# Attention phase: splitting of K, Q and V shared between the Scalar and GpSimd engines, softmax scaling shared between GpSimd and Vector, and a new step order on four engines

A Trainium2 kernel in raw Bass, reviewed for correctness before it was run.

## The reference

~~~python
import numpy as np
import jax
import jax.numpy as jnp
def _softmax(x, axis=-1):
    return jax.nn.softmax(x, axis=axis)
def _gelu(x):
    return jax.nn.gelu(x, approximate=True)
def _silu(x):
    return jax.nn.silu(x)
def _sigmoid(x):
    return jax.nn.sigmoid(x)
def _layernorm(x, axis=-1, eps=1e-05):
    m = jnp.mean(x, axis=axis, keepdims=True)
    v = jnp.var(x, axis=axis, keepdims=True)
    return (x - m) / jnp.sqrt(v + eps)
def _scatter_add(tgt, idx, src, axis=0):
    return tgt.at[idx].add(src)
def _segment_sum(src, seg, n):
    return jax.ops.segment_sum(src, seg, n)
kernel_name = 'mk_xattn_ffn_d1_seqx_r4_076a68'
def setup_inputs(seed: int=0):
    np.random.seed(seed)
    _w = jnp.asarray
    def _rec_inputs():
        import jax
        import jax.numpy as jnp
        _rk = jax.random.key(seed)
        x = -0.0005207 + 1.001 * jax.random.normal(jax.random.fold_in(_rk, 1), (4, 512, 1024), jnp.float32)
        _lenS = 512 - jax.random.randint(jax.random.fold_in(_rk, 7), (4,), 0, max(1, 512 // 4) + 1, jnp.int32)
        _lenS2 = 64 - jax.random.randint(jax.random.fold_in(_rk, 8), (4,), 0, max(1, 64 // 4) + 1, jnp.int32)
        _ctx_4096P = jax.random.normal(jax.random.fold_in(_rk, 11), (4, 16, 1024), jnp.float32)
        _ctx_4096c = jax.random.dirichlet(jax.random.fold_in(_rk, 511), 0.3 * jnp.ones((16,), jnp.float32), (4, 64))
        _ctx_4096t = jnp.einsum('bsk,bkd->bsd', _ctx_4096c, _ctx_4096P)
        _ctx_4096t = _ctx_4096t * jax.lax.rsqrt(jnp.mean(jnp.square(_ctx_4096t)) + 1e-12) * 0.953939
        ctx_4096 = -0.00010331 + 0.999899 * (_ctx_4096t + 0.3 * jax.random.normal(jax.random.fold_in(_rk, 611), (4, 64, 1024), jnp.float32))
        return (x, ctx_4096)
    x, ctx_4096 = _rec_inputs()
    def _L0_xattn_setup():
        import jax, jax.numpy as jnp
        import numpy as np
        B, Q, D = (8, 64, 1024)
        CTX = 1024
        H, KV, HD = (16, 4, 96)
        G = H // KV
        key = jax.random.key(seed)
        ks = jax.random.split(key, 6)
        s = 0.02
        return {'latents': jax.random.normal(ks[0], (B, Q, D), jnp.float32), 'context': jax.random.normal(ks[1], (B, CTX, D), jnp.float32), 'Wq': jax.random.normal(ks[2], (H * HD, D), jnp.float32) * s, 'Wk': jax.random.normal(ks[3], (KV * HD, D), jnp.float32) * s, 'Wv': jax.random.normal(ks[4], (KV * HD, D), jnp.float32) * s, 'Wo': jax.random.normal(ks[5], (D, H * HD), jnp.float32) * s}
    _L0_xattn_all = _L0_xattn_setup()
    _L0_xattn_in = {k: v for k, v in _L0_xattn_all.items() if k in ('Wq', 'Wk', 'Wv', 'Wo')}
    del _L0_xattn_all
    def _L0_ffn_setup():
        import jax, jax.numpy as jnp
        import numpy as np
        HID, INT, LAT, NE, K = (1024, 2048, 512, 8, 2)
        LN_EPS = 1e-05
        def _layernorm(x, gamma, beta):
            mu = jnp.mean(x, axis=-1, keepdims=True)
            var = jnp.var(x, axis=-1, keepdims=True)
            return (x - mu) * jax.lax.rsqrt(var + LN_EPS) * gamma + beta
        key = jax.random.key(seed)
        ks = jax.random.split(key, 8)
        s = lambda d: 1.0 / np.sqrt(d)
        return {'hidden_states': jax.random.normal(ks[0], (4, 512, HID), jnp.float32), 'gate_w': jax.random.normal(ks[1], (HID, NE), jnp.float32) * s(HID), 'up_w': jax.random.normal(ks[2], (HID, INT), jnp.float32) * s(HID), 'down_w': jax.random.normal(ks[3], (INT, HID), jnp.float32) * s(INT), 'fc1_w': jax.random.normal(ks[4], (HID, LAT), jnp.float32) * s(HID), 'fc2_w': jax.random.normal(ks[5], (LAT, HID), jnp.float32) * s(LAT), 'expert_w': jax.random.normal(ks[6], (LAT, LAT), jnp.float32), 'ln_gamma': jnp.ones((HID,), jnp.float32), 'ln_beta': jnp.zeros((HID,), jnp.float32)}
    _L0_ffn_all = _L0_ffn_setup()
    _L0_ffn_in = {k: v for k, v in _L0_ffn_all.items() if k in ('gate_w', 'up_w', 'down_w', 'fc1_w', 'fc2_w', 'expert_w', 'ln_gamma', 'ln_beta')}
    del _L0_ffn_all
    return {'x': x, 'ctx_4096': ctx_4096, 'L0_xattn_Wq': _L0_xattn_in['Wq'], 'L0_xattn_Wk': _L0_xattn_in['Wk'], 'L0_xattn_Wv': _L0_xattn_in['Wv'], 'L0_xattn_Wo': _L0_xattn_in['Wo'], 'L0_ffn_gate_w': _L0_ffn_in['gate_w'], 'L0_ffn_up_w': _L0_ffn_in['up_w'], 'L0_ffn_down_w': _L0_ffn_in['down_w'], 'L0_ffn_fc1_w': _L0_ffn_in['fc1_w'], 'L0_ffn_fc2_w': _L0_ffn_in['fc2_w'], 'L0_ffn_expert_w': _L0_ffn_in['expert_w'], 'L0_ffn_ln_gamma': _L0_ffn_in['ln_gamma'], 'L0_ffn_ln_beta': _L0_ffn_in['ln_beta']}
def reference(x, ctx_4096, L0_xattn_Wq, L0_xattn_Wk, L0_xattn_Wv, L0_xattn_Wo, L0_ffn_gate_w, L0_ffn_up_w, L0_ffn_down_w, L0_ffn_fc1_w, L0_ffn_fc2_w, L0_ffn_expert_w, L0_ffn_ln_gamma, L0_ffn_ln_beta):
    import jax
    import jax.numpy as jnp
    def _L0_xattn_ref(latents, context, Wq, Wk, Wv, Wo):
        import jax, jax.numpy as jnp
        import numpy as np
        B, Q, D = (8, 64, 1024)
        CTX = 1024
        H, KV, HD = (16, 4, 96)
        G = H // KV
        b, q_len, _ = latents.shape
        hidden = jnp.concatenate([context, latents], axis=1)
        s_len = hidden.shape[1]
        q = (latents @ Wq.T).reshape(b, q_len, H, HD)
        k = (hidden @ Wk.T).reshape(b, s_len, KV, HD)
        v = (hidden @ Wv.T).reshape(b, s_len, KV, HD)
        q = q.transpose(0, 2, 1, 3).reshape(b, KV, G, q_len, HD)
        k = k.transpose(0, 2, 1, 3)
        v = v.transpose(0, 2, 1, 3)
        scale = 1.0 / jnp.sqrt(jnp.asarray(HD, q.dtype))
        scores = jnp.einsum('bkgqd,bksd->bkgqs', q, k) * scale
        attn = jax.nn.softmax(scores.astype(jnp.float32), axis=-1).astype(q.dtype)
        out = jnp.einsum('bkgqs,bksd->bkgqd', attn, v)
        out = out.reshape(b, H, q_len, HD).transpose(0, 2, 1, 3).reshape(b, q_len, H * HD)
        return out @ Wo.T
    def _L0_ffn_ref(hidden_states, gate_w, up_w, down_w, fc1_w, fc2_w, expert_w, ln_gamma, ln_beta):
        import jax, jax.numpy as jnp
        import numpy as np
        HID, INT, LAT, NE, K = (1024, 2048, 512, 8, 2)
        LN_EPS = 1e-05
        def _layernorm(x, gamma, beta):
            mu = jnp.mean(x, axis=-1, keepdims=True)
            var = jnp.var(x, axis=-1, keepdims=True)
            return (x - mu) * jax.lax.rsqrt(var + LN_EPS) * gamma + beta
        logits = jnp.einsum('bsh,he->bse', hidden_states, gate_w)
        routing_weights, selected_experts = jax.lax.top_k(logits, K)
        h = jax.nn.relu(jnp.einsum('bsh,hi->bsi', hidden_states, up_w)) ** 2
        shared_out = jnp.einsum('bsi,ih->bsh', h, down_w)
        x_latent = jnp.einsum('bsh,hl->bsl', hidden_states, fc1_w)
        expert_out = jnp.einsum('bsl,lm->bsm', x_latent, expert_w)
        moe_out = expert_out * jnp.sum(routing_weights, axis=-1, keepdims=True)
        routed_out = jnp.einsum('bsl,lh->bsh', moe_out, fc2_w)
        return _layernorm(shared_out + routed_out, ln_gamma, ln_beta)
    x = x + _L0_xattn_ref(_layernorm(x, axis=-1), ctx_4096, L0_xattn_Wq, L0_xattn_Wk, L0_xattn_Wv, L0_xattn_Wo)
    x = x + _L0_ffn_ref(_layernorm(x, axis=-1), L0_ffn_gate_w, L0_ffn_up_w, L0_ffn_down_w, L0_ffn_fc1_w, L0_ffn_fc2_w, L0_ffn_expert_w, L0_ffn_ln_gamma, L0_ffn_ln_beta)
    return x
_drawn_inputs = setup_inputs
def setup_inputs(seed=0):
    import zlib
    import numpy as np
    out = dict(_drawn_inputs(seed))
    spreads = {'L0_ffn_ln_gamma': (1.0, 0.2), 'L0_ffn_ln_beta': (0.0, 0.1)}
    factors = {'L0_xattn_Wq': 3.514, 'L0_xattn_Wk': 3.568}
    for name, (base, spread) in spreads.items():
        noise = np.random.default_rng([zlib.crc32(name.encode()), seed]).standard_normal(out[name].shape)
        drawn = base * np.exp(spread * noise) if base else spread * noise
        out[name] = jnp.asarray(drawn.astype(out[name].dtype))
    for name, factor in factors.items():
        out[name] = (out[name] * factor).astype(out[name].dtype)
    return out
~~~

## The kernel before

This version passed the check below.

Parts that the change does not touch are left out, as marked.

~~~python
import concourse.bass as bass
from concourse import mybir
from contextlib import ExitStack
def xattn_ffn_kernel(nc, x, ctx, wqkv, wo, gate_w, up_w, down_w, fc1_w, fc2_w, expert_w, gamma, beta, out):
    f32 = mybir.dt.float32
    f32r = mybir.dt.float32r
    ALU = mybir.AluOpType
    ACT = mybir.ActivationFunctionType
    AX = mybir.AxisListType
    P = 128
    B, S, D = x.shape
    C = ctx.shape[1]
    T = S + C
    HD = 96
    E = wo.shape[1]
    H = E // HD
    KVE = (wqkv.shape[0] - E) // 2
    KV = KVE // HD
    G = H // KV
    F = up_w.shape[1]
    L = fc1_w.shape[1]
    NE = gate_w.shape[1]
    EPS = 1e-5
    SCALE = float(HD) ** -0.5
    DK = D // P
    ST = S // P
    NT = T // P + 1
    QC, KC = E // P, KVE // P
    FC, LC = F // P, L // P
    NB = S
    assert D == 1024 and S == 512 and C == 64 and NT == 5 and KC == 3 and QC == 12 and G == 4
    def dram(name, shape):
        return nc.dram_tensor(name, shape, f32, kind="Internal").ap()
# ... lines 34 to 43 left out
    with es:
        SLOT = 2 * D
        MM = es.enter_context(nc.sbuf_tensor("operands", [P, 22 * SLOT + 1024], f32r))
        SF = es.enter_context(nc.sbuf_tensor("staging", [P, 6656], f32))
        ident = es.enter_context(nc.sbuf_tensor("ident", [P, P], f32))
        sm = es.enter_context(nc.sbuf_tensor("small", [P, 320], f32))
        PS = es.enter_context(nc.psum_tensor("psum", [P, 8, NB], f32))
        def mmf(a, n, p=P, p0=0):
            return MM[p0:p0 + p, a:a + n]
        def raw(ap):
            return ap.bitcast(f32)
        def slot_hi(s):
# ... lines 56 to 61 left out
        GW = mmf(22 * SLOT, DK * 2 * NE).rearrange("p (k e) -> p k e", k=DK)
# ... lines 63 to 73 left out
        def sem(name, credit=0):
            s = es.enter_context(nc.semaphore(name))
            sems[name] = (s, credit)
            return name
        def ge(e, name, v):
            s, c = sems[name]
            e.wait_ge(s, v + c)
        def hold(e, name, v):
            ge(e, name, v)
            e.sem_inc(idle, 1)
        def inc(ins, name, n=1):
            ins.then_inc(sems[name][0], n)
        idle = es.enter_context(nc.semaphore("idle"))
        def parts3(e, o, lh, ll, rh, rl, first, last):
            e.matmul(o, lh, rh, start=first, stop=False)
            e.matmul(o, lh, rl, start=False, stop=False)
# ... lines 90 to 127 left out
        LN_CHAIN = 18
        def norm_z(tag, xn, last_free):
# ... lines 130 to 140 left out
            def dve_norm(e, b):
                n = [0]
                def link(ins, last=True):
                    n[0] += 1
                    inc(ins, ch)
# ... lines 146 to 174 left out
            def act_hi(e, b, k):
                ge(e, zt, b * DK + k + 1)
                if k < DK - 1:
                    ge(e, fr, (b - 1) * (DK - 1) + k + 1)
                else:
                    last_free(e, b)
                inc(e.activation(zhi[:, k, :], PS[:, 6 + k % 2, :], ACT.Copy), zh)
            def dve_lo(e, b, k):
                ge(e, zh, b * DK + k + 1)
                inc(e.tensor_tensor(zlo[:, k, :], PS[:, 6 + k % 2, :], raw(zhi[:, k, :]), ALU.subtract), zl)
            return load, dve_norm, act_sqrt, pe_t, act_hi, dve_lo, zl, fr, zt
        def mm_groups(e, b, groups, lo_sem, pe_t, wait_bank, slot_of, done, slot_ready=None, after_group=None, free=None):
            for g, chunks in enumerate(groups):
                wait_bank(g)
                for k in range(DK):
                    if g == 0:
# ... lines 191 to 193 left out
                        ge(e, lo_sem, b * DK + k + 1)
                    for c, ch in enumerate(chunks):
                        if k == 0 and slot_ready:
                            slot_ready(ch)
                        s = slot_of(ch)
                        wh, wl = slot_hi(s)[:, k * P:(k + 1) * P], slot_lo(s)[:, k * P:(k + 1) * P]
                        m = parts3(e, PS[:, 3 * (g % 2) + c, :], wh, wl, zhi[:, k, :], zlo[:, k, :], k == 0, k == DK - 1)
                        if k == DK - 1:
                            inc(m, done)
                    if free and g == len(groups) - 1 and k < DK - 1:
                        inc(m, free)
                    if g == 0 and k + 2 < DK:
                        pe_t(e, b, k + 2)
                if after_group:
# ... lines 208 to 242 left out
        def fold_act(e):
            ge(e, f_ld[LC], 16)
            for t in range(LC + 1):
                if t == 1:
                    ge(e, f_t, 1)
                    inc(e.activation(exT[0], PS[:, 0:LC, :], ACT.Copy), f_xhi)
                c = t - 1 if t > 1 else t
                if t != 1:
                    ge(e, f_ld[c], 16)
                    inc(e.activation(f2[0][:, c, :], f2_raw[:, c * D:(c + 1) * D], ACT.Copy), f_hi)
        def fold_evac(e):
            ge(e, f_mm, 1)
            ge(e, f_lo, LC)
            inc(e.activation(fold_out, PS[:, :, :].rearrange("p b n -> p (b n)"), ACT.Copy), f_ev)
        def fold_dve(e):
            for t in range(LC):
                ge(e, f_hi, t + 1)
                inc(e.tensor_tensor(f2[1][:, t, :], f2_raw[:, t * D:(t + 1) * D], raw(f2[0][:, t, :]), ALU.subtract), f_lo)
                if t == 0:
                    ge(e, f_xhi, 1)
                    inc(e.tensor_tensor(exT[1], PS[:, 0:LC, :], raw(exT[0]), ALU.subtract), f_xlo)
        XN = SF[:, 0:ST * D].rearrange("p (t d) -> p t d", t=ST)
        wa_sp, wa_pe, wa_act, wa_dve, wa_lo, wa_tr = weight_prep(
            "wqkv", QC + 2 * KC, lambda j: wqkv[bass.ds(j * P, P), :], 0, 0)
        n_wa = QC + 2 * KC
        BC = B * C
        ctx_raw = SF[:, 4 * D:6 * D].rearrange("p (t d) -> p t d", t=2)
        cT = [mmf(Z0 + i * DK * BC, DK * BC).rearrange("p (k s) -> p k s", k=DK) for i in range(2)]
        STG = 4 * D
        stage = [SF[:, STG + c * NB:STG + (c + 1) * NB] for c in range(3)]
        vstage = [SF[:, STG + 3 * NB + t * KVE:STG + 3 * NB + (t + 1) * KVE] for t in range(2)]
        c_ld, c_t, c_hi, c_lo, c_mm, c_ev, c_st = (sem(f"ctx_{n}") for n in
                                                   ("load", "transposed", "hi", "lo", "product", "staged", "stored"))
        v_w = [MM[:, 15 * SLOT:18 * SLOT].rearrange("p (c h k e) -> p h k c e", c=KC, h=2, k=DK)[:, i] for i in range(2)]
        v_rows = v_d.rearrange("(q s) d -> q s d", s=T)
# ... lines 278 to 300 left out
        def ctx_act(e):
            ge(e, c_t, 1)
            flat = PS[:, 0:4, :].rearrange("p b n -> p (b n)")
            inc(e.activation(mmf(Z0, DK * BC), flat, ACT.Copy), c_hi)
            a_sqrt(e, 0)
            for c in range(KC):
                ge(e, c_mm, c + 1)
                inc(e.activation(stage[c][:, 0:BC], PS[:, 4 + c, 0:BC], ACT.Copy), c_ev)
            for t in range(2):
                ge(e, c_mm, KC + t + 1)
                inc(e.activation(vstage[t], PS[:, t, 0:KVE], ACT.Copy), c_ev)
            for c in range(KC):
                ge(e, c_ev, KC + 2)
                inc(e.dma_start(k_b[c * P:(c + 1) * P, :, S:T], stage[c][:, 0:BC].rearrange("p (b s) -> p b s", b=B)), c_st, 16)
            for t in range(2):
                for h in range(2):
                    inc(e.dma_start(v_rows[(2 * t + h) * KV:(2 * t + h + 1) * KV, S:T, :].rearrange("h s d -> s h d"),
                                    vstage[t][h * C:(h + 1) * C, :].rearrange("p (h d) -> p h d", d=HD)), c_st, 16)
            ge(e, c_st, 16 * (KC + 4))
        def ctx_dve(e):
            ge(e, c_hi, 1)
            inc(e.tensor_tensor(mmf(Z0 + DK * BC, DK * BC), PS[:, 0:4, :].rearrange("p b n -> p (b n)"),
                                raw(mmf(Z0, DK * BC)), ALU.subtract), c_lo)
        a_acc = sem("a_product", 1)
        a_ev = sem("a_staged", 1)
        a_st = [sem(f"a_stored{c}", 16) for c in range(3)]
        a_vst = [sem(f"a_vstored{t}", 16) for t in range(2)]
        A_GROUPS = [[QC, QC + 1, QC + 2]] + [[3 * g, 3 * g + 1, 3 * g + 2] for g in range(QC // 3)]
        NQK = QC + KC
        A_EV = NQK + ST
        a_load, a_norm, a_sqrt, a_pet, a_hi, a_lo, a_zl, a_fr, a_zt = norm_z(
            "a", XN, lambda e, b: ge(e, a_acc, b * A_EV))
        def a_sp(e):
            hold(e, wa_tr, n_wa)
            with e.Fori(0, B) as b:
                a_load(e, x_r, b)
        def a_pe(e):
            ge(e, c_ev, KC + 2)
            with e.Fori(0, B) as b:
                def wait_bank(g):
                    ge(e, a_ev, b * A_EV + (3 * (g - 1) if g >= 2 else 0))
                mm_groups(e, b, A_GROUPS, a_zl, a_pet, wait_bank, lambda ch: ch, a_acc)
                for g in range(2):
                    ge(e, a_ev, b * A_EV + 3 * (len(A_GROUPS) - 1 + g))
                    for k in range(DK):
                        for c in range(2):
# ... lines 347 to 350 left out
                            if k == DK - 1:
                                inc(m, a_acc)
                        if g == 1 and k < DK - 1:
                            inc(m, a_fr)
        def a_act(e):
            def body(b, last):
                for k in range(DK):
                    a_hi(e, b, k)
                for g, chunks in enumerate(A_GROUPS):
                    for c, ch in enumerate(chunks):
                        n = 3 * g + c
                        ge(e, a_acc, b * A_EV + n + 1)
                        ge(e, a_st[c], b * (16 * len(A_GROUPS)) + 16 * g)
                        inc(e.activation(stage[c], PS[:, 3 * (g % 2) + c, :], ACT.Copy, scale=SCALE if ch < QC else 1.0), a_ev)
                        ge(e, a_ev, b * A_EV + n + 1)
                        if ch < QC:
                            dst = q_d[bass.ds(b * E + ch * P, P), :]
                        else:
                            dst = k_d[bass.ds(b * KVE + (ch - QC) * P, P), 0:S]
                        inc(e.dma_start(dst, stage[c]), a_st[c], 16)
                    if g == 2 and not last:
                        a_sqrt(e, b + 1)
                for t in range(ST):
                    n = NQK + t
                    g, c = t // 2, t % 2
                    ge(e, a_acc, b * A_EV + n + 1)
                    ge(e, a_vst[c], b * (16 * (ST // 2)) + 16 * g)
                    inc(e.activation(vstage[c], PS[:, 3 * ((g + 1) % 2) + c, 0:KVE], ACT.Copy), a_ev)
                    ge(e, a_ev, b * A_EV + n + 1)
                    dst = v_rows[bass.ds(b * KV, KV), t * P:(t + 1) * P, :].rearrange("h s d -> s h d")
                    inc(e.dma_start(dst, vstage[c].rearrange("p (h d) -> p h d", d=HD)), a_vst[c], 16)
            with e.Fori(0, B - 1) as b:
                body(b, False)
            body(B - 1, True)
        def a_dve(e):
            with e.Fori(0, B) as b:
                a_norm(e, b)
                for k in range(DK):
                    a_lo(e, b, k)
        def a_stored(e):
            for c in range(3):
                ge(e, a_st[c], 16 * B * len(A_GROUPS))
            for t in range(2):
                ge(e, a_vst[t], 16 * B * (ST // 2))
        WO0 = 6
        wo_v = wo.rearrange("(i p) e -> p i e", p=P)
        wb_sp, wb_pe, wb_act, wb_dve, wb_lo, wb_tr = weight_prep(
            "wo", QC, lambda j: wo_v[:, :, bass.ds(j * P, P)], WO0, 0)
        NG = B * KV
        NH = NG * G
        KB, VB, PB, QB = 0, 4 * T, 4608, Z0
        VW = HD
        kp = [[mmf(KB + p * 2 * T + i * T, T, HD) for i in range(2)] for p in range(2)]
        vp = [[mmf(VB + (2 * p + i) * NT * VW, NT * VW).rearrange("p (j d) -> p j d", j=NT) for i in range(2)] for p in range(2)]
        qp = [[mmf(QB + (2 * p + i) * G * S, G * S, HD) for i in range(2)] for p in range(2)]
        pt = [[mmf(PB + (2 * j + i) * S, S) for i in range(2)] for j in range(NT)]
        assert VB + 4 * NT * VW <= PB and PB + 2 * NT * S <= WO0 * SLOT
        pu = [[SF[:, (hp * ST + u) * T:(hp * ST + u + 1) * T] for u in range(ST)] for hp in range(2)]
        OS0 = 2 * ST * T
        os_ = [SF[0:HD, OS0 + r * S:OS0 + (r + 1) * S] for r in range(2)]
        su = [PS[:, 2 * i:2 * i + 2, :].rearrange("p b n -> p (b n)") for i in range(2)]
        TB = [4, 5, 6, 4, 5]
        b_ld = [sem(f"b_loaded{p}") for p in range(2)]
        b_sp, b_S, b_T = sem("b_split"), sem("b_scores"), sem("b_transposed", 10)
        b_mx, b_ex, b_hi, b_lo = sem("b_max"), sem("b_exp", 2), sem("b_hi"), sem("b_lo", 5)
        b_pv, b_oe = sem("b_pv", 4), sem("b_o_left", 1)
        b_rc, b_nm = sem("b_recip"), sem("b_normalised")
        b_os = [sem(f"b_o_stored{r}", 16) for r in range(2)]
        def b_loads(e, g, p):
            q = [
                e.dma_start(raw(kp[p][1]), k_d[bass.ds(g * HD, HD), :]),
                e.dma_start(raw(qp[p][1]).rearrange("p (h s) -> p h s", h=G),
                            q_d[bass.ds(g * (G * HD), G * HD), :].rearrange("(h p) s -> p h s", p=HD)),
                e.dma_start(raw(vp[p][1])[:, 0:ST, 0:HD], v_d[bass.ds(g * T, S), :].rearrange("(j p) d -> p j d", p=P)),
                e.dma_start(raw(vp[p][1])[0:C, ST, 0:HD], v_d[bass.ds(g * T + S, C), :]),
            ]
            for d in q:
                inc(d, b_ld[p], 16)
        def b_sp_eng(e):
            a_stored(e)
            b_loads(e, 0, 0)
            def body(i, last):
                for hh in range(2 * G):
                    n = i * (2 * G) + hh
                    p, a, r = hh // G, hh % G, hh % 2
                    if a == 0 and not (last and p == 1):
                        g = i * 2 + p
                        hold(e, b_pv, g * G)
                        b_loads(e, g + 1, 1 - p)
                    hold(e, b_oe, n + 1)
                    inc(e.dma_start(o_d[bass.ds(n * HD, HD), :], os_[r]), b_os[r], 16)
                    if last and hh == G - 1:
                        c_first_loads(e)
            with e.Fori(0, NG // 2 - 1) as i:
                body(i, False)
            body(NG // 2 - 1, True)
        def b_pool(e):
            cnt = [0]
            def split(hi, lo, base, done=True):
                inc(e.tensor_copy(hi, raw(lo)), b_ph)
                cnt[0] += 1
                ge(e, b_ph, base + cnt[0])
                m = e.tensor_tensor(lo, raw(lo), raw(hi), ALU.subtract)
                if done:
                    inc(m, b_sp)
            def pieces(names, p, base):
                for nm in names:
                    if nm == "k":
                        split(kp[p][0], kp[p][1], base)
                    elif nm == "v":
                        split(vp[p][0][:, 0:ST, 0:HD], vp[p][1][:, 0:ST, 0:HD], base, False)
                        split(vp[p][0][0:C, ST, 0:HD], vp[p][1][0:C, ST, 0:HD], base)
                    else:
                        a = int(nm[1])
                        split(qp[p][0][:, a * S:(a + 1) * S], qp[p][1][:, a * S:(a + 1) * S], base)
            hold(e, b_ld[0], 64)
            pieces(["k", "q0", "v", "q1", "q2", "q3"], 0, 0)
            per = cnt[0]
            def body(i, last):
                for hh in range(2 * G):
                    n = i * (2 * G) + hh
                    p, a, r = hh // G, hh % G, hh % 2
                    if not (last and p == 1):
                        if a == 0:
                            cnt[0] = 0
                            hold(e, b_ld[1 - p], (i + 1 + p) * 64)
                        pieces([["k", "q0"], ["v", "q1"], ["q2"], ["q3"]][a], 1 - p, (i * 2 + p + 1) * per)
            with e.Fori(0, NG // 2 - 1) as i:
                body(i, False)
            body(NG // 2 - 1, True)
        b_ph = sem("b_pool_hi")
        def b_pe(e):
            def scores(m, p, a, u):
                if u == 0:
                    ge(e, b_sp, six(m, a) + [2, 4, 5, 6][a])
                ge(e, b_ex, m * ST + u - 1)
                qh, ql = (t[:, a * S + u * P:a * S + (u + 1) * P] for t in qp[p])
                parts3(e, su[u % 2][:, 0:S], qh, ql, kp[p][0][:, 0:S], kp[p][1][:, 0:S], True, True)
                inc(parts3(e, su[u % 2][:, S:T], qh, ql, kp[p][0][:, S:T], kp[p][1][:, S:T], True, True), b_S)
            def transp(n, hp, j):
                if j == 0:
                    ge(e, b_nm, n * ST + ST)
                if j != 2:
                    wait = hold if j == ST else ge
                    wait(e, b_lo, n * NT + [-1, 0, 0, 1, 2][j])
                w = P if j < ST else C
                for u in range(ST):
                    m = e.transpose(PS[0:w, TB[j], u * P:(u + 1) * P], pu[hp][u][:, j * P:j * P + w], ident[:])
                inc(m, b_T)
            def pv(n, p, a, j):
                if j == 0:
                    ge(e, b_oe, n)
                    if a == 0:
                        ge(e, b_sp, six(n, a) + 3)
                ge(e, b_lo, n * NT + j + 1)
                w = P if j < ST else C
                vh, vl = (t[0:w, j, :] for t in vp[p])
                ph, pl = (t[0:w, :] for t in pt[j])
                m = parts3(e, PS[0:HD, 7, :], vh, vl, ph, pl, j == 0, j == NT - 1)
                if j == NT - 1:
                    inc(m, b_pv)
            cur = [0, 0]
            def six(m, a):
                return cur[1]
            def body(i, last):
                for hh in range(2 * G):
                    n = i * (2 * G) + hh
                    p, a = hh // G, hh % G
                    nx = None if (last and hh == 2 * G - 1) else n + 1
                    pn, an = ((hh + 1) // G) % 2, (hh + 1) % G
                    gn = i * 2 + (hh + 1) // G
                    def s(u):
                        if nx is not None:
                            cur[1] = gn * 6
                            scores(nx, pn, an, u)
                    def v(j):
                        cur[1] = (i * 2 + p) * 6
                        pv(n, p, a, j)
                    hp = hh % 2
                    for step in ("t0", "s0", "t1", "s1", "t2", "v0", "s2", "t3", "v1", "s3", "t4", "v2", "v3", "v4"):
                        q = int(step[1])
                        {"t": lambda: transp(n, hp, q), "s": lambda: s(q), "v": lambda: v(q)}[step[0]]()
            ge(e, wb_lo, QC)
            cur[1] = 0
            for u in range(ST):
                scores(0, 0, 0, u)
            with e.Fori(0, NG // 2 - 1) as i:
                body(i, False)
            body(NG // 2 - 1, True)
        def b_act(e):
            def exps(m, mp, u):
                if u == 0:
                    ge(e, b_T, (m - 1) * NT)
                ge(e, b_mx, m * ST + u + 1)
                inc(e.activation(pu[mp][u], su[u % 2][:, 0:T], ACT.Exp, bias=negmax[:, mp * ST + u:mp * ST + u + 1],
                                 accum_out=rsum[:, mp * ST + u:mp * ST + u + 1]), b_ex)
            def hi(n, j):
                ge(e, b_T, n * NT + j + 1)
                if j == 0:
                    ge(e, b_pv, n)
                w = P if j < ST else C
                inc(e.activation(pt[j][0][0:w, :], PS[0:w, TB[j], :], ACT.Copy), b_hi)
            def body(i, last):
                for hh in range(2 * G):
                    n = i * (2 * G) + hh
                    r = hh % 2
                    nx = not (last and hh == 2 * G - 1)
                    for j in range(NT):
                        hi(n, j)
                        if j < ST and nx:
                            exps(n + 1, (hh + 1) % 2, j)
                    ge(e, b_pv, n + 1)
                    ge(e, b_os[r], i * (16 * G) + 16 * (hh // 2))
                    inc(e.activation(os_[r], PS[0:HD, 7, :], ACT.Copy), b_oe)
            for u in range(ST):
                exps(0, 0, u)
            with e.Fori(0, NG // 2 - 1) as i:
                body(i, False)
            body(NG // 2 - 1, True)
        def b_dve(e):
            def mx(m, mp, u):
                ge(e, b_S, m * ST + u + 1)
                inc(e.tensor_reduce(negmax[:, mp * ST + u:mp * ST + u + 1], su[u % 2][:, 0:T], AX.X, ALU.max, negate=True), b_mx)
            def norm(m, mp, u):
                c = slice(mp * ST + u, mp * ST + u + 1)
                ge(e, b_ex, m * ST + u + 1)
                inc(e.reciprocal(rrec[:, c], rsum[:, c]), b_rc)
                ge(e, b_rc, m * ST + u + 1)
                inc(e.tensor_scalar(pu[mp][u], pu[mp][u], rrec[:, c], None, ALU.mult), b_nm)
            def lo(n, j):
                ge(e, b_hi, n * NT + j + 1)
                w = P if j < ST else C
                inc(e.tensor_tensor(pt[j][1][0:w, :], PS[0:w, TB[j], :], raw(pt[j][0][0:w, :]), ALU.subtract), b_lo)
            def body(i, last):
                for hh in range(2 * G):
                    n = i * (2 * G) + hh
                    nx = not (last and hh == 2 * G - 1)
                    mp = (hh + 1) % 2
                    for j in range(NT):
                        lo(n, j)
                        if nx:
                            if j < ST:
                                mx(n + 1, mp, j)
                            if j >= 1:
                                norm(n + 1, mp, j - 1)
            for u in range(ST):
                mx(0, 0, u)
                norm(0, 0, u)
            with e.Fori(0, NG // 2 - 1) as i:
                body(i, False)
            body(NG // 2 - 1, True)
        halves = [SF[:, h * NB:(h + 1) * NB] for h in range(2)]
        j_ld = [sem(f"job_raw{h}") for h in range(2)]
        j_hi, j_lo = sem("job_hi"), sem("job_lo", 2)
        up_v = up_w.rearrange("(k p) n -> p k n", p=P)
        fc_v = fc1_w.rearrange("(k p) n -> p k n", p=P)
        def job_src(j, h):
            kind, c = j
            if kind == "e":
                w, c = (down_w, c) if c < FC else (w_d, c - FC)
                return w[c * P:(c + 1) * P, h * NB:(h + 1) * NB]
            return (up_v if kind == "u" else fc_v)[:, h * (DK // 2):(h + 1) * (DK // 2), c * P:(c + 1) * P]
        def job_slot(j):
            return FC + j[1] % 2 if j[0] == "f" else j[1]
        def job_load(e, j, m):
            for h in range(2):
                src = job_src(j, h)
                hold(e, j_lo, m * 2 + h - 1)
                o = halves[h] if len(src.shape) == 2 else halves[h].rearrange("p (k e) -> p k e", k=DK // 2)
                inc(e.dma_start(o, src), j_ld[h], 16)
        def job_part(j, h, part):
            return part(job_slot(j))[:, h * NB:(h + 1) * NB]
        def job_hi(e, j, m, free=None):
            if free:
                free()
            for h in range(2):
                ge(e, j_ld[h], m * 16 + 16)
                inc(e.activation(job_part(j, h, slot_hi), halves[h], ACT.Copy), j_hi)
        def job_lo(e, j, m, done):
            for h in range(2):
                ge(e, j_hi, m * 2 + h + 1)
                inc(e.tensor_tensor(job_part(j, h, slot_lo), halves[h], raw(job_part(j, h, slot_hi)), ALU.subtract), j_lo)
            ge(e, j_lo, m * 2 + 2)
            e.sem_inc(sems[done][0], 1)
        D_GROUPS = [[("u", 0), ("u", 1), ("u", 2)], [("u", 3), ("u", 4), ("u", 5)], [("f", 0), ("u", 6), ("u", 7)],
                    [("f", 1), ("u", 8), ("u", 9)], [("f", 2), ("u", 10), ("u", 11)], [("u", 12), ("u", 13)],
                    [("f", 3), ("u", 14), ("u", 15)]]
        JOBS_C = {0: [("u", 0), ("u", 1)], 1: [("u", 2), ("u", 3)], 2: [("u", 4)], 3: [("u", 5)]}
        JOBS_FIRST = {-1: D_GROUPS[2], 0: D_GROUPS[3], 1: [("u", 10), ("u", 11)], 2: [("f", 2), ("u", 12), ("u", 13)],
                      3: D_GROUPS[6], 4: [("f", 0)]}
        JOBS_MID = {-1: [("f", 1)], 2: [("f", 2)], 3: [("f", 3)], 4: [("f", 0)]}
        JOBS_LAST = {-1: [("f", 1)], 0: [("e", 0), ("e", 1), ("e", 2)], 1: [("e", 3), ("e", 4), ("e", 5)],
                     2: [("f", 2), ("e", 6), ("e", 7)], 3: [("f", 3), ("e", 8), ("e", 9)], 4: [("e", 10), ("e", 11)],
                     5: [("e", 12), ("e", 13)], 6: [("e", 14), ("e", 15)]}
        def flat(jobs):
            return [(at, j) for at in sorted(jobs) for j in jobs[at]]
        N_C = len(flat(JOBS_C))
        N_FIRST = len(flat(JOBS_FIRST))
        N_MID = len(flat(JOBS_MID))
        N_LAST = len(flat(JOBS_LAST))
        M_FIRST = N_C
        M_MID = M_FIRST + N_FIRST
        M_LAST = M_MID + N_MID * (B - 2)
        M_E = M_LAST + N_LAST
        d_up, d_fc, e_sl = sem("d_up_slots"), sem("d_fc_slots"), sem("e_slots")
        DONE = {"u": d_up, "f": d_fc, "e": e_sl}
        CU = QC // 4
        cu = [[mmf(QB + (2 * u + i) * CU * P, CU * P).rearrange("p (c s) -> p c s", c=CU) for i in range(2)] for u in range(4)]
        assert 8 * CU * P <= 2 * G * S
        XR = SF[:, 5 * D:6 * D]
# ... lines 661 to 669 left out
        def c_load_unit(e, b, t, u):
            n = b * ST + t
            hold(e, cc_use, n * 4 + u - 3)
            src = o_d[bass.ds(b * E + u * CU * P, CU * P), t * P:(t + 1) * P]
            inc(e.dma_start(raw(cu[u][1]), src.rearrange("(c p) s -> p c s", p=P)), cc_ld[u], 16)
        def c_first_loads(e):
            hold(e, b_pv, (NG - 1) * G)
            for r in range(2):
                ge(e, b_os[r], H // 2 * 16)
            for u in range(4):
                c_load_unit(e, 0, 0, u)
        def c_sp_eng(e):
            def load_x(n):
                inc(e.dma_start(XR, x_r[bass.ds(n * P, P), :]), cc_xl, 16)
            def tiles(b, t0, jobs=None):
                m = 0
                for r in range(2):
                    hold(e, b_os[r], b * (H // 2 * 16) + H // 2 * 16)
                for t in range(t0, ST):
                    n = b * ST + t
                    for u in range(4):
                        c_load_unit(e, b, t, u)
                    hold(e, cc_x1, n)
                    inc(e.dma_start(x1_d[bass.ds(n * P - P, P), :], XR), cc_st, 16)
                    hold(e, cc_st, n * 16)
                    load_x(n)
                    for j in (jobs or {}).get(t, []):
                        job_load(e, j, m)
                        m += 1
            hold(e, b_pv, NH)
            for r in range(2):
                ge(e, b_os[r], NH // 2 * 16)
# ... lines 702 to 706 left out
            tiles(B - 1, 0, JOBS_C)
            hold(e, cc_x1, B * ST)
            inc(e.dma_start(x1_d[(B * ST - 1) * P:B * ST * P, :], XR), cc_st, 16)
            ge(e, cc_st, B * ST * 16)
        def c_act(e):
            def tiles(b, jobs=None):
                m = 0
                for t in range(ST):
                    n = b * ST + t
                    for u in range(4):
                        ge(e, cc_ld[u], n * 16 + 16)
                        inc(e.activation(cu[u][0], raw(cu[u][1]), ACT.Copy), cc_hi)
                    for j in (jobs or {}).get(t, []):
                        job_hi(e, j, m)
# ... lines 721 to 725 left out
        def c_pool(e):
            def tiles(b, jobs=None):
                m = 0
                for t in range(ST):
                    n = b * ST + t
                    for u in range(4):
                        ge(e, cc_hi, n * 4 + u + 1)
                        inc(e.tensor_tensor(cu[u][1], raw(cu[u][1]), raw(cu[u][0]), ALU.subtract), cc_lo)
                    for j in (jobs or {}).get(t, []):
                        job_lo(e, j, m, DONE[j[0]])
# ... lines 736 to 739 left out
        def c_pe(e):
            ge(e, b_ex, NH * ST)
            with e.Fori(0, B) as b:
                for t in range(ST):
                    n = b * ST + t
                    ge(e, cc_x1, n - 1)
                    for k in range(QC):
# ... lines 747 to 750 left out
                        for h in range(2):
                            hs = slice(h * NB, (h + 1) * NB)
                            m = parts3(e, PS[:, 2 * (t % 2) + h, :], cu[u][0][:, c, :], cu[u][1][:, c, :],
                                       wh[:, hs], wl[:, hs], k == 0, k == QC - 1)
# ... lines 755 to 768 left out
        D_ALL = [c for g in D_GROUPS for c in g]
        D_CUM = [sum(len(x) for x in D_GROUPS[:g + 1]) for g in range(len(D_GROUPS))]
        ND = len(D_ALL)
        assert ND == FC + LC == 20 and FC == 16 and LC == 4
        d_ev, d_sq = sem("d_staged", 1), sem("d_squared")
        d_st = [sem(f"d_stored{r}", 16) for r in range(2)]
        d_gm, d_gc = sem("d_gate_product"), sem("d_gate_chain", 1)
        d_gw = sem("d_gate_weights")
        GC = 7
        def jobs_of(b):
            if isinstance(b, int):
                return (JOBS_FIRST, M_FIRST) if b == 0 else (JOBS_LAST, M_LAST)
            return JOBS_MID, b * N_MID + (M_MID - N_MID)
        def d_sp_eng(e):
            for b in (0, None, B - 1):
                def run(b, n_before):
                    for m, (at, j) in enumerate(flat(jobs_of(b)[0])):
                        job_load(e, j, n_before + m)
                if b is not None:
                    run(b, jobs_of(b)[1])
                else:
                    with e.Fori(1, B - 1) as r:
                        run(r, jobs_of(r)[1])
        def d_pool(e):
            for b in (0, None, B - 1):
                def run(b, n_before):
                    for m, (at, j) in enumerate(flat(jobs_of(b)[0])):
                        job_lo(e, j, n_before + m, DONE[j[0]])
                if b is not None:
                    run(b, jobs_of(b)[1])
                else:
                    with e.Fori(1, B - 1) as r:
                        run(r, jobs_of(r)[1])
        def d_pe(e):
# ... lines 803 to 807 left out
            with e.Fori(0, B) as b:
                def wait_bank(g):
                    ge(e, d_ev, b * ND + (D_CUM[g - 2] if g >= 2 else 0))
                def slot_ready(ch):
                    if ch[0] == "u":
                        ge(e, d_up, ch[1] + 1)
                    else:
                        ge(e, d_fc, b * LC + ch[1] + 1)
                def gate(g):
                    if g:
                        return
                    ge(e, d_gw, 18)
                    for t in range(ST):
                        ts = slice(t * P, (t + 1) * P)
                        for k in range(DK):
                            e.matmul(PS[:, 6, t * 2 * NE:(t + 1) * 2 * NE], zhi[:, k, ts], GW[:, k, :], start=k == 0, stop=False)
                            m = e.matmul(PS[:, 6, t * 2 * NE:t * 2 * NE + NE], zlo[:, k, ts], GW[:, k, 0:NE],
                                         start=False, stop=k == DK - 1)
                    inc(m, d_gm)
                mm_groups(e, b, D_GROUPS, d_zl, pet, wait_bank, job_slot, d_acc, slot_ready, gate, d_fr)
        def d_act(e):
            def body(b, last):
                jobs, m0 = jobs_of(b)
                m = [0]
                def run(at, b):
                    for j in jobs.get(at, []):
                        done_before = {("f", 0): (0, 4), ("f", 1): (-1, 6), ("f", 2): (0, 2), ("f", 3): (0, 3)}
                        free = None
                        if j[0] == "e":
                            free = lambda: ge(e, d_acc, b * ND + D_ALL.index(("u", j[1])) + 1)
                        elif j[0] == "f" and not (isinstance(b, int) and b == 0 and at <= 0):
                            db, g = done_before[j]
                            free = lambda: ge(e, d_acc, (b + db) * ND + D_CUM[g])
# ... lines 841 to 874 left out
        def d_dve(e):
            def body(b, last):
                for k in range(DK):
                    d_lo(e, b, k)
# ... lines 879 to 908 left out
        NK = FC + LC
        EU = NK // 4
# ... lines 911 to 921 left out
        E_CHAIN = 13
# ... lines 923 to 930 left out
        def e_sp_eng(e):
# ... lines 932 to 940 left out
            e_load_x1(e, 0)
            def rest(b, t0):
                for t in range(t0, ST):
                    for u in range(4):
# ... lines 945 to 949 left out
        def e_pool(e):
            def split(n, u):
                ge(e, e_hi, n * 4 + u + 1)
                inc(e.tensor_tensor(eu[u][1], raw(eu[u][1]), raw(eu[u][0]), ALU.subtract), e_lo)
# ... lines 954 to 987 left out
        def e_act(e):
            def hi(n, u):
                ge(e, e_ld[u], n * 16 + 16)
                inc(e.activation(eu[u][0], raw(eu[u][1]), ACT.Copy), e_hi)
            def step(b, t, more):
                n, r = b * ST + t, t % 2
                if more:
# ... lines 995 to 1016 left out
        def e_dve(e):
            ge(e, e_gb, 32)
            with e.Fori(0, B) as b:
                for t in range(ST):
                    n, r = b * ST + t, t % 2
                    q = [0]
                    def link(ins, last=True):
                        q[0] += 1
                        inc(ins, e_ch)
# ... lines 1026 to 1111 left out
_P = "L0_xattn_"
_F = "L0_ffn_"
def kernel(**inputs):
# ... lines 1115 to 1133 left out
    aps = [nc.dram_tensor(k, v.shape, mybir.dt.from_np(v.dtype), kind="ExternalInput").ap() for k, v in arrays.items()]
    out = nc.dram_tensor("out", arrays["in_x"].shape, mybir.dt.float32, kind="ExternalOutput").ap()
# ... lines 1136 to 1139 left out
~~~

## The change

The change rebalances the attention phase. The rounded high halves of K, Q and V are now made by the Scalar engine in `piece_hi`, GpSimd only subtracts in `piece_lo`, and GpSimd also takes the softmax scaling of query tiles 0 and 1 while Vector keeps tiles 2 and 3. The reciprocal becomes its own step on Vector, with one semaphore per scaling engine. The per-head order on TensorE, Scalar and Vector is rearranged so that the next head's scores start before the current head's transposes.

~~~diff
--- before.py
+++ after.py
@@ -413,9 +413,9 @@
         b_ld = [sem(f"b_loaded{p}") for p in range(2)]
         b_sp, b_S, b_T = sem("b_split"), sem("b_scores"), sem("b_transposed", 10)
         b_mx, b_ex, b_hi, b_lo = sem("b_max"), sem("b_exp", 2), sem("b_hi"), sem("b_lo", 5)
         b_pv, b_oe = sem("b_pv", 4), sem("b_o_left", 1)
-        b_rc, b_nm = sem("b_recip"), sem("b_normalised")
+        b_rc, b_nm, b_np = sem("b_recip"), sem("b_scaled"), sem("b_scaled_by_pool")
         b_os = [sem(f"b_o_stored{r}", 16) for r in range(2)]
         def b_loads(e, g, p):
             q = [
                 e.dma_start(raw(kp[p][1]), k_d[bass.ds(g * HD, HD), :]),
@@ -443,39 +443,47 @@
                         c_first_loads(e)
             with e.Fori(0, NG // 2 - 1) as i:
                 body(i, False)
             body(NG // 2 - 1, True)
+        PIECES = [[], ["k", "q0"], ["v", "q1"], ["q2", "q3"]]
+        FIRST = ["k", "q0", "v", "q1", "q2", "q3"]
+        def piece(nm, p):
+            if nm == "k":
+                return [(kp[p][0], kp[p][1])]
+            if nm == "v":
+                return [(vp[p][0][:, 0:ST, 0:HD], vp[p][1][:, 0:ST, 0:HD]), (vp[p][0][0:C, ST, 0:HD], vp[p][1][0:C, ST, 0:HD])]
+            a = int(nm[1])
+            return [tuple(t[:, a * S:(a + 1) * S] for t in qp[p])]
+        def piece_hi(e, nm, p):
+            for hi, lo in piece(nm, p):
+                m = e.activation(hi, raw(lo), ACT.Copy)
+            inc(m, b_ph)
+        def piece_lo(e, nm, p, k):
+            ge(e, b_ph, k + 1)
+            for hi, lo in piece(nm, p):
+                m = e.tensor_tensor(lo, raw(lo), raw(hi), ALU.subtract)
+            inc(m, b_sp)
         def b_pool(e):
-            cnt = [0]
-            def split(hi, lo, base, done=True):
-                inc(e.tensor_copy(hi, raw(lo)), b_ph)
-                cnt[0] += 1
-                ge(e, b_ph, base + cnt[0])
-                m = e.tensor_tensor(lo, raw(lo), raw(hi), ALU.subtract)
-                if done:
-                    inc(m, b_sp)
-            def pieces(names, p, base):
-                for nm in names:
-                    if nm == "k":
-                        split(kp[p][0], kp[p][1], base)
-                    elif nm == "v":
-                        split(vp[p][0][:, 0:ST, 0:HD], vp[p][1][:, 0:ST, 0:HD], base, False)
-                        split(vp[p][0][0:C, ST, 0:HD], vp[p][1][0:C, ST, 0:HD], base)
-                    else:
-                        a = int(nm[1])
-                        split(qp[p][0][:, a * S:(a + 1) * S], qp[p][1][:, a * S:(a + 1) * S], base)
-            hold(e, b_ld[0], 64)
-            pieces(["k", "q0", "v", "q1", "q2", "q3"], 0, 0)
-            per = cnt[0]
+            def norm(m, mp, u):
+                c = slice(mp * ST + u, mp * ST + u + 1)
+                hold(e, b_rc, m * ST + u + 1)
+                inc(e.tensor_scalar(pu[mp][u], pu[mp][u], rrec[:, c], None, ALU.mult), b_np)
+            for k, nm in enumerate(FIRST):
+                piece_lo(e, nm, 0, k)
+            for u in range(2):
+                norm(0, 0, u)
             def body(i, last):
                 for hh in range(2 * G):
                     n = i * (2 * G) + hh
-                    p, a, r = hh // G, hh % G, hh % 2
-                    if not (last and p == 1):
-                        if a == 0:
-                            cnt[0] = 0
-                            hold(e, b_ld[1 - p], (i + 1 + p) * 64)
-                        pieces([["k", "q0"], ["v", "q1"], ["q2"], ["q3"]][a], 1 - p, (i * 2 + p + 1) * per)
+                    p, a = hh // G, hh % G
+                    nx = not (last and hh == 2 * G - 1)
+                    todo = [] if last and p == 1 else PIECES[a]
+                    done = (i * 2 + p + 1) * 6 + sum(len(q) for q in PIECES[:a])
+                    for u in range(2):
+                        if nx:
+                            norm(n + 1, (hh + 1) % 2, u)
+                        if u < len(todo):
+                            piece_lo(e, todo[u], 1 - p, done + u)
             with e.Fori(0, NG // 2 - 1) as i:
                 body(i, False)
             body(NG // 2 - 1, True)
         b_ph = sem("b_pool_hi")
@@ -488,9 +496,10 @@
                 parts3(e, su[u % 2][:, 0:S], qh, ql, kp[p][0][:, 0:S], kp[p][1][:, 0:S], True, True)
                 inc(parts3(e, su[u % 2][:, S:T], qh, ql, kp[p][0][:, S:T], kp[p][1][:, S:T], True, True), b_S)
             def transp(n, hp, j):
                 if j == 0:
-                    ge(e, b_nm, n * ST + ST)
+                    ge(e, b_np, n * 2 + 2)
+                    ge(e, b_nm, n * 2 + 2)
                 if j != 2:
                     wait = hold if j == ST else ge
                     wait(e, b_lo, n * NT + [-1, 0, 0, 1, 2][j])
                 w = P if j < ST else C
@@ -526,9 +535,9 @@
                     def v(j):
                         cur[1] = (i * 2 + p) * 6
                         pv(n, p, a, j)
                     hp = hh % 2
-                    for step in ("t0", "s0", "t1", "s1", "t2", "v0", "s2", "t3", "v1", "s3", "t4", "v2", "v3", "v4"):
+                    for step in ("s0", "t0", "s1", "t1", "t2", "s2", "t3", "v0", "t4", "s3", "v1", "v2", "v3", "v4"):
                         q = int(step[1])
                         {"t": lambda: transp(n, hp, q), "s": lambda: s(q), "v": lambda: v(q)}[step[0]]()
             ge(e, wb_lo, QC)
             cur[1] = 0
@@ -553,16 +562,29 @@
             def body(i, last):
                 for hh in range(2 * G):
                     n = i * (2 * G) + hh
                     r = hh % 2
+                    p, a = hh // G, hh % G
                     nx = not (last and hh == 2 * G - 1)
-                    for j in range(NT):
-                        hi(n, j)
-                        if j < ST and nx:
-                            exps(n + 1, (hh + 1) % 2, j)
+                    todo = [] if last and p == 1 else PIECES[a]
+                    for step in ("h0", "e0", "h1", "h2", "e1", "h3", "c0", "h4", "e2", "e3"):
+                        q = int(step[1])
+                        if step[0] == "h":
+                            hi(n, q)
+                        elif step[0] == "e" and nx:
+                            exps(n + 1, (hh + 1) % 2, q)
+                        elif step[0] == "c" and todo:
+                            if a == 1:
+                                ge(e, b_ld[1 - p], (i + 1 + p) * 64)
+                            piece_hi(e, todo[0], 1 - p)
                     ge(e, b_pv, n + 1)
                     ge(e, b_os[r], i * (16 * G) + 16 * (hh // 2))
                     inc(e.activation(os_[r], PS[0:HD, 7, :], ACT.Copy), b_oe)
+                    for nm in todo[1:]:
+                        piece_hi(e, nm, 1 - p)
+            ge(e, b_ld[0], 64)
+            for nm in FIRST:
+                piece_hi(e, nm, 0)
             for u in range(ST):
                 exps(0, 0, u)
             with e.Fori(0, NG // 2 - 1) as i:
                 body(i, False)
@@ -570,12 +592,14 @@
         def b_dve(e):
             def mx(m, mp, u):
                 ge(e, b_S, m * ST + u + 1)
                 inc(e.tensor_reduce(negmax[:, mp * ST + u:mp * ST + u + 1], su[u % 2][:, 0:T], AX.X, ALU.max, negate=True), b_mx)
-            def norm(m, mp, u):
+            def recip(m, mp, u):
                 c = slice(mp * ST + u, mp * ST + u + 1)
                 ge(e, b_ex, m * ST + u + 1)
                 inc(e.reciprocal(rrec[:, c], rsum[:, c]), b_rc)
+            def norm(m, mp, u):
+                c = slice(mp * ST + u, mp * ST + u + 1)
                 ge(e, b_rc, m * ST + u + 1)
                 inc(e.tensor_scalar(pu[mp][u], pu[mp][u], rrec[:, c], None, ALU.mult), b_nm)
             def lo(n, j):
                 ge(e, b_hi, n * NT + j + 1)
@@ -585,17 +609,18 @@
                 for hh in range(2 * G):
                     n = i * (2 * G) + hh
                     nx = not (last and hh == 2 * G - 1)
                     mp = (hh + 1) % 2
-                    for j in range(NT):
-                        lo(n, j)
-                        if nx:
-                            if j < ST:
-                                mx(n + 1, mp, j)
-                            if j >= 1:
-                                norm(n + 1, mp, j - 1)
+                    for step in ("m0", "l0", "m1", "l1", "r0", "l2", "m2", "l3", "r1", "m3", "l4", "r2", "n2", "r3", "n3"):
+                        q = int(step[1])
+                        if step[0] == "l":
+                            lo(n, q)
+                        elif nx:
+                            {"m": mx, "r": recip, "n": norm}[step[0]](n + 1, mp, q)
             for u in range(ST):
                 mx(0, 0, u)
+                recip(0, 0, u)
+            for u in (2, 3):
                 norm(0, 0, u)
             with e.Fori(0, NG // 2 - 1) as i:
                 body(i, False)
             body(NG // 2 - 1, True)
~~~

## The check

The check is the build for the chip, then a run in the instruction-level simulator with its race detector on. The run must end, and the outputs must be finite and agree with the reference within bounds. The ways it can end:

A. it passes
B. a data race: two accesses to the same memory (SBUF, PSUM or DRAM) that nothing orders, a PSUM bank conflict among them
C. a semaphore race: a wait that different increments can meet, or an increment or clear that is not ordered with a wait and can change what the wait sees
D. deadlock or hang: instructions wait on each other for ever, whether the build finds the cycle, the simulator stops, or the run times out
E. NaN or inf turns up in an output or on the way
F. wrong values: finite, but they differ from the reference by more than the check allows
G. a read of memory that was never written or still holds another tile's data, or an access out of bounds
H. the build refuses the kernel: no space, an operand or instruction that the hardware rules do not allow, or a check of the builder such as low-precision accumulation
I. the chip stops the program with an error

## The review, before the run

**Piece counters.**
- Scalar raises `b_ph` once per piece: six in `FIRST`, then 0+2+2+2 per group from `PIECES`.
- GpSimd waits `done + u + 1` with `done = (i*2+p+1)*6 + sum(...)`. For group 15 (i=7, p=0) the base is 90, which equals 6 + 14*6 increments.
- The piece order k, q0, v, q1, q2, q3 is the same on both engines. TensorE's `[2, 4, 5, 6][a]` and `+ 3` waits on `b_sp` therefore keep their meaning.
- "v" is two instructions with the increment on the second. This relies on in-order completion within an engine. The earlier GpSimd code relied on the same for `b_sp`.

**Prefetch buffers.**
- SP loads group g+1 after `hold(e, b_pv, g * G)`, so group g-1 has left buffer 1-p.
- Scalar waits `ge(e, b_ld[1 - p], (i + 1 + p) * 64)` at a==1 before the first write. Four DMAs of 16 per load give exactly those values.
- The a==2 and a==3 pieces follow that wait on the same engine.
- Scalar reads `lo` before GpSimd overwrites it, through `b_ph`.
- The skip at `last and p == 1` is the same on SP, Scalar and GpSimd.

**Scaling split.**
- `b_np` and `b_nm` each get 2 in the prologue plus 2 for each of 63 heads, 128 in total. The last `transp` waits 63*2+2 = 128 on both.
- GpSimd waits `b_rc` at m*4+u+1. The reciprocal behind that count waited `b_ex`, so Scalar's write of `pu` is ordered transitively.
- Vector still waits `b_rc` before it uses `rrec`. The Trainium skill's VectorE page says a same-engine read of a fresh [P,1] scalar needs this wait.
- The GpSimd operands `pu` and `rrec` are in SBUF, so its lack of PSUM access is not touched.

**Reuse of small columns and `pu`.**
- `exps(m,0)` waits for the transposes of head m-2, and those waited for both scaling engines.
- The new `rsum`, `rrec` and `pu` writes therefore follow the GpSimd reads two heads earlier.
- `negmax` is covered by `b_S` through TensorE's `b_ex` wait.

**PSUM banks.**
- Scores `su[u%2]` wait for the exp two tiles back, and that exp waited for the max.
- Transposes use banks 4, 5, 6, 4, 5 and wait `b_lo` at n*5 + [-1,0,0,1,2]. `t2` has no wait of its own, but `t0` and `t1` still precede it and cover lo(n-1,2).
- Bank 7 is guarded by `b_oe` and `b_pv`. The open PV group is interleaved only with work in other banks.

**Deadlock, the place that deserves the least trust.** One head:
- `s0` and `s1` need exp(n,2) and exp(n,3), both from the previous head. `t0` needs last head's scalings.
- Vector's `m0` needs `s0`. Scalar's `h0` needs `t0`, then `e0` needs `m0`.
- `s2` needs `e0`, `t3` needs `l0`, and `t4` needs `l1`, which follows `m1` (`s1`) and `h1`.
- `s3` needs `e1`, which follows `h2` (`t2`) and `m1`.
- `l3` needs `h3` (`t3`), `m3` needs `s3`, and `l4` needs `h4` (`t4`). `c0` before `h4` waits only on loads that do not depend on this head.
- `v4` needs `l4`. The output copy and the trailing piece follow `v4`.
- GpSimd's second piece waits for that trailing piece, but both scalings of the head come before it, so the next `t0` is not held up.
- Next-group pieces are ready a head or more early: k and q0 at a==1 for scores at a==3, and q2 at a==3 for scores at the next group's a==1.

The prologue closes too. Scalar's six pieces need only `b_ld[0]`, and Vector's mx/recip alternation asks for nothing that it holds back itself.

**Leaving the phase.** `c_first_loads` overwrites only `qp[0]`, after `b_pv` reaches 60; the last prefetch goes to `qp[1]`. `b_ex` still totals 256 for `c_pe`.

**Numerics and build.** The arithmetic is the same, only on other engines. Scalar already makes high halves with `ACT.Copy` elsewhere. The small residual risks are `tensor_scalar` on GpSimd and a use of `b_nm` in lines not shown.

A 0.86, B 0.04, C 0.02, D 0.04, E 0.005, F 0.015, G 0.005, H 0.01, I 0.005.

Forecast: A

## The result

The version passed the check.

## Which parts matter

Each of these was run through the same check:

- the change without its part at lines 492 to 530 (from `ge(e, b_nm, n * ST + ST)`) of the kernel before: deadlocked ("DeadlockException: Deadlock detected! / simulate(): machine quiescent with 6 timeline(s) still parked — deadlock: /   core 0 I-10730: parked on DeviceAcquire { device: Engine { engine: DVE, component: WAIT_STAGE }, role: OTHER, parts: DeviceParts { mask: 65535, mode: 0 } }")

## Why

**The TensorE waits on the scaled rows, shown by the left-out run.** Scaling is now split: Vector raises `b_nm` twice per head (n2, n3) and GpSimd raises `b_np` twice. `transp` waits `ge(e, b_np, n * 2 + 2)` and `ge(e, b_nm, n * 2 + 2)`. The two prologue scalings meet the value 2 for n = 0. Each of the other 63 heads adds 2 to each semaphore, so both end at 128, which the last head's wait asks for.

Leaving out the part at lines 492 to 530 puts back `ge(e, b_nm, n * ST + ST)` and the old TensorE order together, and that run deadlocked. The counts explain it.
- In TensorE's code, the prologue scores come first, then t0 of head 0, then s0. There t0 waits for `b_nm` to reach 4.
- In Vector's code, the prologue raises `b_nm` to 2, then m0 comes, and n2 and n3 come later in the body. There m0 waits for the fifth `b_S`, which s0 raises.
- So TensorE stands at t0, ahead of s0, and Vector stands at m0, ahead of n2. Each waits for something that lies behind the other's stop.

The message names Vector's wait stage, which fits. It does not say which instruction I-10730 is.

The run does not separate the two edits of that part. By the code, the old count alone is enough. With s0 first, m0 passes, but l0 needs h0, h0 needs t0, and n2 still comes after l0 (not run). The new counts with the old order show no cycle on reading (not run).

**The cycle within a head.** In the new order, s0 and s1 need the previous head's exponentials, s0 also waits on `b_sp` for its split pieces, and t0 needs its scalings and the previous head's l3, by its `b_lo` wait. Vector's m0 then follows s0, Scalar's h0 follows t0, and e0 follows m0. Further on, s2 needs e0, t3 needs l0, t4 needs l1, and s3 needs e1. Each holder stands earlier in its own engine's order than anything that depends on the waiter.

**Piece counts.** Scalar raises `b_ph` once per piece: 6 in `FIRST`, then 6 for each of 15 prefetched groups, 96 in all. GpSimd's last base is (7*2+0+1)*6 = 90, so its last wait is 96. The old code raised `b_ph` 7 times per group, because "v" counted twice. A base of 7 would make the last waits exceed 96 and hang (not run).

**Prefetched buffers.** SP loads after `hold(e, b_pv, g * G)`. Scalar waits `ge(e, b_ld[1 - p], (i + 1 + p) * 64)` before the first piece at a == 1. GpSimd overwrites `lo` only after `ge(e, b_ph, k + 1)`. Without that wait its in-place subtraction would race with Scalar's read (not run).

**`pu` and `rrec` across engines.** GpSimd waits `hold(e, b_rc, m * ST + u + 1)`. The reciprocal behind that count waited on `b_ex`, so Scalar's write of `pu` is ordered before the scaling. Reuse two heads later waits on `b_T`, and those transposes waited on both scaling semaphores. With only the `b_nm` wait kept, nothing would order TensorE's reads of tiles 0 and 1 after GpSimd's writes (not run).

**Not settled.** Only one part was left out in a run. The other orderings rest on the code and on the full version's pass.

## On a chip

The piece "v" is two GpSimd instructions with one increment on the second, and the skill's GPSIMD page says that consecutive GpSimd instructions are not a barrier between its eight cores, so whether that increment covers the first on a chip rests on completion order that no run here shows. Vector and GpSimd now both scale `pu`; by the skill's SBUF page they may block each other over the shared port pair, which affects speed, and no timing is shown.

## The review in hindsight

The review was right, and the decisive step was its walk through one head: "`s0` and `s1` need exp(n,2) and exp(n,3), both from the previous head. `t0` needs last head's scalings." It named deadlock as the place of least trust, which is where the left-out run failed. Its total for the scaling semaphores, "The last `transp` waits 63*2+2 = 128 on both", rests on the new count of two per head and engine; the version that deadlocked kept the old wait, together with the old TensorE order.

One thing it did not spell out is what the old wait would have done against the new increments. `n * ST + ST` asks for 4 at head 0, where Vector has given 2. It also excused the single increment for the two-instruction piece "v" by in-order completion and the earlier code, without asking whether that holds for GpSimd's separate cores. The simulator run did not contradict it.

## What to carry to other kernels

When work that one semaphore counted is split between two engines, recount every wait on that semaphore and give the consumer one wait per producer. Check the first trip with numbers: compare what the prologue raises with what the first wait asks for. Then place each waiter and holder in its own engine's order, because a count that is too high becomes a deadlock when the missing increments come after work that depends on the waiter.
